# A change to a kernel

A Trainium2 kernel in Tile for eight cores. Each change is traced through the code before it is run; then its result is given, and at the end why.

## The inputs

From the reference program:

~~~python
kernel_name = 'mk_conv_seq_d1_conv_nhwc256_f00ea6'
~~~

The reference program's inputs, by name, type and shape, before any split over the cores:

~~~text
x: bfloat16 [16, 64, 64, 256]
L0_conv_qkv_w: bfloat16 [256, 768]
L0_conv_qkv_b: bfloat16 [768]
L0_conv_proj_w: bfloat16 [256, 256]
L0_conv_proj_b: bfloat16 [256]
L0_conv_n1_w: bfloat16 [256]
L0_conv_n1_b: bfloat16 [256]
L0_conv_n2_w: bfloat16 [256]
L0_conv_n2_b: bfloat16 [256]
L0_conv_mlp_w1: bfloat16 [256, 512]
L0_conv_mlp_b1: bfloat16 [512]
L0_conv_mlp_w2: bfloat16 [512, 256]
L0_conv_mlp_b2: bfloat16 [256]
~~~

## The kernel

This version passes the check below.

~~~python
import numpy as np
import concourse.bass as bass
import concourse.tile as tile
from concourse import mybir
from concourse.libnrt import ArmIdentity
from concourse.kernels.custom_comms.operand import get_peer_info
BF = mybir.dt.bfloat16
F32 = mybir.dt.float32
U16 = mybir.dt.uint16
ACT = mybir.ActivationFunctionType
ALU = mybir.AluOpType
POOL = mybir.EngineType.Pool
SP = mybir.EngineType.SP
NARM = 512
Q0 = [0, 10, 19, 28, 37, 46, 55]
QN = [10, 9, 9, 9, 9, 9, 9]
K0 = [0, 9, 18, 27, 36, 45, 53]
GROUPS = [[0, 1, 2, 3], [4, 5, 6]]
STYPE = [0, 1, 1, 1, 1, 1, 2]
SCALE = 32 ** -0.5
BIG = -30000.0
def input_shard_spec():
    return {"x": (("core_a", "core_b", "hbm"), None, None, None)}
def _rel(s, i):
    return min(max(i - 1, 0), 61) - K0[s]
def _mask_tables():
    left = np.zeros((128, 128), np.float32)
    for r in range(9):
        for a in range(11):
            for b in range(11):
                if not (r <= a <= r + 2):
                    left[r, a * 11 + b] = BIG
                if not (r <= b <= r + 2):
                    left[9 + r, a * 11 + b] = BIG
    offs = {}
    cols = []
    o = 0
    for ty, s in ((0, 0), (1, 1), (2, 6)):
        for gi, g in enumerate(GROUPS):
            offs[(ty, gi)] = o
            for blk in g:
                for i in range(Q0[s], Q0[s] + QN[s]):
                    for j in range(Q0[blk], Q0[blk] + QN[blk]):
                        v = np.zeros(32, np.float32)
                        v[_rel(s, i)] = 1.0
                        v[9 + _rel(blk, j)] = 1.0
                        cols.append(v)
                        o += 1
    right = np.stack(cols, axis=1)
    l4 = np.zeros((128, 128), np.float32)
    r4 = np.zeros((128, o), np.float32)
    for g in range(4):
        l4[32 * g:32 * g + 32] = left[:32]
        r4[32 * g:32 * g + 32] = right
    return l4, r4, offs, o
def kernel(tc, ins, outs):
    nc = tc.nc
    I = {k.replace("L0_conv_", ""): v for k, v in ins.items()}
    x2d = I["x"].rearrange("b h w c -> (b h w) c")
    out2d = outs[0].rearrange("b h w c -> (b h w) c")
    l4, r4, moffs, mtot = _mask_tables()
    l4_d = nc.inline_tensor(l4, name="mask_left")
    r4_d = nc.inline_tensor(r4, name="mask_right")
    eye_d = nc.inline_tensor(np.eye(128, dtype=np.float32), name="eye128")
    log2pa = {}
    for k in range(NARM):
        a = ArmIdentity(k, n=NARM)
        log2pa[(a.node_id_4, a.logical)] = a.pa
    from contextlib import ExitStack
    es = ExitStack()
    with es:
        sb = lambda name, bufs: es.enter_context(tc.sbuf_pool(name=name, bufs=bufs))
        cp = sb("const", 1)
        xp = sb("xp", 2)
        hp = sb("hp", 2)
        ap = sb("ap", 1)
        qkp = sb("qkp", 2)
        vp = sb("vp", 2)
        pp = sb("pp", 2)
        rp = sb("rp", 2)
        tp = sb("tp", 2)
        gp = sb("gp", 2)
        op = sb("op", 2)
        sp = sb("sp", 2)
        psS = es.enter_context(tc.psum_pool(name="psS", bufs=1))
        psO = es.enter_context(tc.psum_pool(name="psO", bufs=1))
        psW = es.enter_context(tc.psum_pool(name="psW", bufs=2))
        xT = [xp.tile([128, 2, 4096], BF, name=f"xT{i}", tag="xT") for i in range(2)]
        def load(img):
            for j in range(4):
                nc.sync.dma_start_transpose(
                    xT[img][:, :, j * 1024:(j + 1) * 1024],
                    x2d[img * 4096 + j * 1024: img * 4096 + (j + 1) * 1024, :],
                )
        def const(shape, dt, name):
            return cp.tile(shape, dt, name=name)
        wqkv_raw = const([128, 2, 768], BF, "wqkv_raw")
        wqkv = const([128, 2, 768], BF, "wqkv")
        wp = const([128, 2, 256], BF, "wp")
        w1_raw = const([128, 2, 512], BF, "w1_raw")
        w1 = const([128, 2, 512], BF, "w1")
        w2 = const([128, 4, 256], BF, "w2")
        vecs = const([128, 18], BF, "vecs")
        vecf = const([128, 18], F32, "vecf")
        b2b = const([128, 2, 256], BF, "b2b")
        ident = const([128, 128], BF, "ident")
        ml = const([128, 128], BF, "ml")
        mr = const([128, mtot], BF, "mr")
        ones = const([128, 32], BF, "ones")
        half = const([128, 1], F32, "half")
        qkb = const([128, 4], F32, "qkb")
        pbe = const([128, 2], F32, "pbe")
        b1e = const([128, 4], F32, "b1e")
        vbb = const([128, 2], BF, "vbb")
        load(0)
        nc.scalar.dma_start(wqkv_raw[:], I["qkv_w"].rearrange("(k p) m -> p k m", p=128))
        nc.scalar.dma_start(wp[:], I["proj_w"].rearrange("(k p) m -> p k m", p=128))
        nc.scalar.dma_start(w1_raw[:], I["mlp_w1"].rearrange("(k p) m -> p k m", p=128))
        nc.scalar.dma_start(w2[:], I["mlp_w2"].rearrange("(k p) m -> p k m", p=128))
        with nc.allow_non_contiguous_dma("small vectors"):
            for nm, c, n in (("n1_w", 0, 2), ("n1_b", 2, 2), ("n2_w", 4, 2), ("n2_b", 6, 2), ("qkv_b", 8, 6), ("proj_b", 14, 2)):
                nc.scalar.dma_start(vecs[:, c:c + n], I[nm].rearrange("(m p) -> p m", p=128))
            b1c = const([128, 4], BF, "b1c")
            nc.scalar.dma_start(b1c[:], I["mlp_b1"].rearrange("(m p) -> p m", p=128))
            for t in range(2):
                nc.scalar.dma_start(b2b[:, t, :], I["mlp_b2"][:].partition_broadcast(128))
        nc.gpsimd.dma_start(ident[:], eye_d[:])
        nc.gpsimd.dma_start(ml[:], l4_d[:])
        nc.gpsimd.dma_start(mr[:], r4_d[:])
        nc.vector.memset(ones[:], 1.0)
        nc.vector.memset(half[:], 0.5)
        nc.vector.tensor_copy(vecf[:, 0:16], vecs[:, 0:16])
        for k in range(2):
            nc.vector.tensor_scalar(wqkv[:, k, :], wqkv_raw[:, k, :], vecf[:, k:k + 1], None, op0=ALU.mult)
            nc.vector.tensor_scalar(w1[:, k, :], w1_raw[:, k, :], vecf[:, 4 + k:5 + k], None, op0=ALU.mult)
        for m in range(6):
            pb = psW.tile([128, 512], F32, name="pw", tag="w")
            for k in range(2):
                nc.tensor.matmul(pb[:, 0:1], wqkv_raw[:, k, m * 128:(m + 1) * 128], vecs[:, 2 + k:3 + k], start=(k == 0), stop=(k == 1))
            if m < 4:
                nc.vector.tensor_tensor(qkb[:, m:m + 1], pb[:, 0:1], vecf[:, 8 + m:9 + m], op=ALU.add)
            else:
                nc.vector.tensor_tensor(vbb[:, m - 4:m - 3], pb[:, 0:1], vecf[:, 8 + m:9 + m], op=ALU.add)
        for m in range(2):
            pb = psW.tile([128, 512], F32, name="pw", tag="w")
            for k in range(2):
                nc.tensor.matmul(pb[:, 0:1], wp[:, k, m * 128:(m + 1) * 128], vbb[:, k:k + 1], start=(k == 0), stop=(k == 1))
            nc.vector.tensor_tensor(pbe[:, m:m + 1], pb[:, 0:1], vecf[:, 14 + m:15 + m], op=ALU.add)
        for m in range(4):
            pb = psW.tile([128, 512], F32, name="pw", tag="w")
            for k in range(2):
                nc.tensor.matmul(pb[:, 0:1], w1_raw[:, k, m * 128:(m + 1) * 128], vecs[:, 6 + k:7 + k], start=(k == 0), stop=(k == 1))
            nc.vector.tensor_tensor(b1e[:, m:m + 1], pb[:, 0:1], b1c[:, m:m + 1], op=ALU.add)
        def asinh(dst, src, t0, n):
            x = src[:, :, t0:t0 + n]
            u = tp.tile([128, 2, 512], F32, name="u", tag="u")
            L = tp.tile([128, 2, 512], BF, name="L", tag="L")
            sg = tp.tile([128, 2, 512], BF, name="sg", tag="sg")
            uu = u[:, :, :n]
            nc.scalar.activation(uu, x, ACT.Square)
            nc.vector.tensor_scalar(uu, uu, 1.0, None, op0=ALU.add)
            nc.gpsimd.tensor_tensor(uu, uu, half[:, 0:1].unsqueeze(2).to_broadcast([128, 2, n]), op=ALU.pow)
            nc.vector.tensor_scalar(sg[:, :, :n].bitcast(U16), x.bitcast(U16), 0x7FFF, None, op0=ALU.bitwise_and)
            nc.vector.tensor_tensor(uu, sg[:, :, :n], uu, op=ALU.add)
            nc.scalar.activation(L[:, :, :n], uu, ACT.Ln)
            sg = tp.tile([128, 2, 512], BF, name="sg2", tag="sg2")
            nc.vector.tensor_scalar(sg[:, :, :n].bitcast(U16), x.bitcast(U16), 0x8000, 0x3F80, op0=ALU.bitwise_and, op1=ALU.bitwise_or)
            nc.gpsimd.tensor_tensor(dst[:, :, t0:t0 + n], L[:, :, :n], sg[:, :, :n], op=ALU.mult)
        def qkv(h1, s):
            Kt = qkp.tile([128, 2, 7, 121], BF, name="Kt", tag="K")
            Qt = qkp.tile([128, 2, 640], BF, name="Qt", tag="Q")
            Vt = vp.tile([128, 7, 256], BF, name="Vt", tag="V")
            Wt = qkp.tile([128, 2, 7, 121], BF, name="Wt", tag="W")
            h1v = h1[:].rearrange("p k (r c) -> p k r c", c=64)
            for k in range(2):
                for b in range(7):
                    nc.gpsimd.tensor_copy(Wt[:, k, b, :].rearrange("p (r c) -> p r c", c=11),
                                          h1v[:, k, K0[s]:K0[s] + 11, K0[b]:K0[b] + 11])
            nq = QN[s] * 64
            hn = nq // 2
            for hh in range(2):
                for b0, nb in ((0, 4), (4, 3)):
                    ps = psW.tile([128, 512], F32, name="pw", tag="w")
                    for k in range(2):
                        nc.tensor.matmul(ps[:, :nb * 121], wqkv[:, k, (2 + hh) * 128:(3 + hh) * 128],
                                         Wt[:, k, b0:b0 + nb, :].rearrange("p b t -> p (b t)"), start=(k == 0), stop=(k == 1))
                    nc.vector.tensor_scalar(Kt[:, hh, b0:b0 + nb, :].rearrange("p b t -> p (b t)"), ps[:, :nb * 121], qkb[:, 2 + hh:3 + hh], None, op0=ALU.add)
                for j in range(2):
                    ps = psW.tile([128, 512], F32, name="pw", tag="w")
                    t0 = Q0[s] * 64 + j * hn
                    for k in range(2):
                        nc.tensor.matmul(ps[:, :hn], wqkv[:, k, hh * 128:(hh + 1) * 128], h1[:, k, t0:t0 + hn], start=(k == 0), stop=(k == 1))
                    nc.vector.tensor_scalar(Qt[:, hh, j * hn:(j + 1) * hn], ps[:, :hn], qkb[:, hh:hh + 1], None, op0=ALU.add)
            for b0 in range(0, 7, 2):
                nb = min(2, 7 - b0)
                ps = psW.tile([128, 512], F32, name="pw", tag="w")
                for b in range(nb):
                    for k in range(2):
                        nc.tensor.matmul(ps[:121, b * 256:(b + 1) * 256], Wt[:, k, b0 + b, :], wqkv[:, k, 512:768], start=(k == 0), stop=(k == 1))
                nc.vector.tensor_copy(Vt[:121, b0:b0 + nb, :], ps[:121, :nb * 256].rearrange("p (b c) -> p b c", b=nb))
            return Qt, Kt, Vt
        def attn(A, s, QKV):
            Qt, Kt, Vt = QKV
            nr = QN[s]
            Qv = Qt[:].rearrange("p h (r c) -> p h r c", c=64)
            Av = A[:].rearrange("p h (r c) -> p h r c", c=64)
            for gi, grp in enumerate(GROUPS):
                offs = {}
                o = 0
                for b in grp:
                    offs[b] = o
                    o += nr * QN[b]
                n = o
                mo = moffs[(STYPE[s], gi)]
                for hh in range(2):
                    S = psS.tile([128, 4, 512], F32, name="S", tag="S")
                    for g in range(4):
                        nc.tensor.matmul(S[:121, g, :n], ml[32 * g:32 * g + 18, :121], mr[32 * g:32 * g + 18, mo:mo + n],
                                         start=True, stop=False, tile_position=(32 * g, 0))
                    for b in grp:
                        w = QN[b]
                        for g in range(4):
                            nc.tensor.matmul(S[:121, g, offs[b]:offs[b] + nr * w],
                                             Kt[32 * g:32 * g + 32, hh, b, :],
                                             Qv[32 * g:32 * g + 32, hh, 0:nr, Q0[b]:Q0[b] + w],
                                             start=False, stop=(b == grp[-1]), tile_position=(32 * g, 0))
                    P = pp.tile([128, 4, 370], BF, name="P", tag="P")
                    nc.scalar.activation(P[:121, :, :n], S[:121, :, :n], ACT.Exp, scale=SCALE)
                    O = psO.tile([128, 512], F32, name="O", tag="O")
                    D = psO.tile([128, 512], F32, name="D", tag="D")
                    for g in range(4):
                        nc.tensor.matmul(D[32 * g:32 * g + 32, :n], ones[:121, :32], P[:121, g, :n],
                                         start=True, stop=True, tile_position=(0, 32 * g))
                    for b in grp:
                        w = QN[b]
                        for g in range(4):
                            nc.tensor.matmul(O[32 * g:32 * g + 32, offs[b]:offs[b] + nr * w],
                                             Vt[:121, b, hh * 128 + 32 * g:hh * 128 + 32 * g + 32],
                                             P[:121, g, offs[b]:offs[b] + nr * w],
                                             start=True, stop=True, tile_position=(0, 32 * g))
                    r = rp.tile([128, 370], F32, name="r", tag="r")
                    nc.scalar.activation(r[:, :n], D[:, :n], ACT.Ln)
                    nc.scalar.activation(r[:, :n], r[:, :n], ACT.Exp, scale=-1.0)
                    lo = 0
                    if gi == 0:
                        lo = nr * 10
                        nc.vector.tensor_tensor(Av[:, hh, Q0[s]:Q0[s] + nr, 0:10],
                                                O[:, :lo].rearrange("p (r c) -> p r c", c=10),
                                                r[:, :lo].rearrange("p (r c) -> p r c", c=10), op=ALU.mult)
                    c0 = 10 if gi == 0 else 37
                    nc.vector.tensor_tensor(
                        Av[:, hh, Q0[s]:Q0[s] + nr, c0:c0 + 27].rearrange("p r (b c) -> p b r c", c=9),
                        O[:, lo:n].rearrange("p (b r c) -> p b r c", b=3, c=9),
                        r[:, lo:n].rearrange("p (b r c) -> p b r c", b=3, c=9), op=ALU.mult)
        def proj(A, xt, t0):
            for m in range(2):
                ps = psW.tile([128, 512], F32, name="pw", tag="w")
                for hh in range(2):
                    nc.tensor.matmul(ps[:], wp[:, hh, m * 128:(m + 1) * 128], A[:, hh, t0:t0 + 512], start=(hh == 0), stop=(hh == 1))
                nc.vector.scalar_tensor_tensor(xt[:, m, t0:t0 + 512], ps[:], pbe[:, m:m + 1], xt[:, m, t0:t0 + 512], op0=ALU.add, op1=ALU.add)
        def mlp(img, h2, xt, t0):
            G = gp.tile([128, 4, 512], BF, name="G", tag="G")
            S = psS.tile([128, 4, 512], F32, name="S", tag="S")
            for m in range(4):
                for k in range(2):
                    nc.tensor.matmul(S[:, m, :], w1[:, k, m * 128:(m + 1) * 128], h2[:, k, t0:t0 + 512], start=(k == 0), stop=(k == 1))
                nc.scalar.activation(G[:, m, :], S[:, m, :], ACT.Gelu, bias=b1e[:, m:m + 1])
            for j in range(2):
                ps = psW.tile([128, 512], F32, name="pw", tag="w")
                for t in range(2):
                    for k in range(4):
                        nc.tensor.matmul(ps[:, t * 256:(t + 1) * 256], G[:, k, j * 256 + t:j * 256 + 256:2], w2[:, k, :], start=(k == 0), stop=False)
                    for c in range(2):
                        nc.tensor.matmul(ps[:, t * 256 + c * 128:t * 256 + (c + 1) * 128],
                                         xt[:, c, t0 + j * 256 + t:t0 + j * 256 + 256:2], ident[:], start=False, stop=(c == 1))
                ot = op.tile([128, 512], BF, name="ot", tag="ot")
                nc.vector.tensor_tensor(ot[:], ps[:], b2b[:].rearrange("p t c -> p (t c)"), op=ALU.add)
                send(img, t0 + j * 256, ot)
        def send(img, tok, ot):
            st = sp.tile([128, 7, 512], BF, name="st", tag="st")
            dst = lambda q: out2d[(q * 2 + img) * 4096 + tok:(q * 2 + img) * 4096 + tok + 256, :].rearrange("(p t) c -> p (t c)", t=2)
            with tc.collective(replica_groups=[list(range(8))], shared_outs=[st[:]], sems=1, alternate_barrier_sems=True) as cc:
                sem = cc.sems[0]
                for arm in tc.SwitchCoreId([POOL, SP], n=NARM):
                    r = arm.logical % 8
                    base = arm.logical - r
                    root = log2pa[(arm.node_id_4, base)]
                    if r != 0:
                        pi = get_peer_info(arm.pa, root)
                        cc.remote_dma(st[:, r - 1, :], ot[:], remote_sem=sem, pid=pi.peer_pid,
                                      routing_id=pi.peer_routing_id, dma_engine_mask=pi.peer_dma_mask)
                    else:
                        tot = sum(bin(get_peer_info(log2pa[(arm.node_id_4, base + q)], arm.pa).peer_dma_mask).count("1") for q in range(1, 8))
                        cc.wait_entry_barrier(synchronizes=[st[:]])
                        cc.wait_inc(sem, tot, acquire=[st[:]])
                        nc.sync.dma_start(dst(0), ot[:])
                        for q in range(1, 8):
                            nc.sync.dma_start(dst(q), st[:, q - 1, :])
        h1 = [None, None]
        def front(img):
            h1[img] = hp.tile([128, 2, 4096], BF, name=f"h1_{img}", tag="h")
            for j in range(8):
                asinh(h1[img], xT[img], j * 512, 512)
        def attention(img):
            A = ap.tile([128, 2, 4096], BF, name=f"A{img}", tag="A")
            for s in range(7):
                attn(A, s, qkv(h1[img], s))
            return A
        def back(img, A):
            h2 = hp.tile([128, 2, 4096], BF, name=f"h2_{img}", tag="h")
            for j in range(8):
                proj(A, xT[img], j * 512)
                asinh(h2, xT[img], j * 512, 512)
            nc.scalar.preload_act_table_set("gelu_and_others")
            for j in range(8):
                mlp(img, h2, xT[img], j * 512)
        SET = "natural_log_exp_and_others"
        nc.scalar.preload_act_table_set(SET)
        front(0)
        load(1)
        A = attention(0)
        front(1)
        back(0, A)
        nc.scalar.preload_act_table_set(SET)
        A = attention(1)
        back(1, A)
~~~

## The check

Each version is built for the chip and then run in the instruction-level simulator with its race detector on. The run must end, and the outputs must be finite and agree with the reference within bounds. A version can fail by a data race, a semaphore race, a deadlock, NaN or inf, wrong values, a read of memory that it has not written, or a refusal by the build. The simulator fills memory that was never written with NaN and refuses most reads of bytes that still belong to an earlier tile. Tile gives a tile its slot at its first write; tiles of one tag take their slots in the order in which the code first writes them, while other ready work may be reordered; a deadlock over slots is found when the kernel is built. The race detector takes semaphore waits and drains, with what follows from them, as order. Queue order serves between TensorE's matmuls and transposes, except in the row-tile case below; on another engine it does not order a compute instruction's write after an earlier compute instruction's read, whatever the distance. It also counts as data races, when nothing orders them, two engines on one PSUM bank and 32-partition quadrant, reads included; two matmuls from different row tiles of one tiling mode into one bank and quadrant; and two Pool instructions in which different Q7 cores both read or both write the same 16 partitions, the cores being counted from each operand's start partition. A wait on an engine's compute instruction covers its earlier compute instructions. Most reads of SBUF or PSUM bytes last written under another tensor's name are refused, padding included.

## Change 1, to the kernel above

~~~diff
--- before.py
+++ after.py
@@ -12,9 +12,9 @@
 POOL = mybir.EngineType.Pool
 SP = mybir.EngineType.SP
 NARM = 512
-Q0 = [0, 10, 19, 28, 37, 46, 55]
-QN = [10, 9, 9, 9, 9, 9, 9]
-K0 = [0, 9, 18, 27, 36, 45, 53]
+Q0 = [0, 9, 18, 27, 36, 45, 54]
+QN = [9, 9, 9, 9, 9, 9, 10]
+K0 = [0, 8, 17, 26, 35, 44, 53]
 GROUPS = [[0, 1, 2, 3], [4, 5, 6]]
 STYPE = [0, 1, 1, 1, 1, 1, 2]
 SCALE = 32 ** -0.5
@@ -70,212 +70,252 @@
     es = ExitStack()
     with es:
         sb = lambda name, bufs: es.enter_context(tc.sbuf_pool(name=name, bufs=bufs))
+        es.enter_context(tc.manual_schedule(engines={mybir.EngineType.Activation}))
         cp = sb("const", 1)
-        xp = sb("xp", 2)
-        hp = sb("hp", 2)
-        ap = sb("ap", 1)
+        xp = sb("xp", 16)
+        hp = sb("hp", 3)
+        h2p = sb("h2p", 4)
         qkp = sb("qkp", 2)
+        wp_ = sb("wp_", 1)
         vp = sb("vp", 2)
         pp = sb("pp", 2)
         rp = sb("rp", 2)
         tp = sb("tp", 2)
-        gp = sb("gp", 2)
+        gp = sb("gp", 4)
         op = sb("op", 2)
         sp = sb("sp", 2)
         psS = es.enter_context(tc.psum_pool(name="psS", bufs=1))
         psO = es.enter_context(tc.psum_pool(name="psO", bufs=1))
         psW = es.enter_context(tc.psum_pool(name="psW", bufs=2))
-        xT = [xp.tile([128, 2, 4096], BF, name=f"xT{i}", tag="xT") for i in range(2)]
+        xT = [[xp.tile([128, 2, 512], BF, name=f"xT{i}_{j}", tag="xT") for j in range(8)] for i in range(2)]
         def load(img):
-            for j in range(4):
-                nc.sync.dma_start_transpose(
-                    xT[img][:, :, j * 1024:(j + 1) * 1024],
-                    x2d[img * 4096 + j * 1024: img * 4096 + (j + 1) * 1024, :],
-                )
+            for j in range(8):
+                nc.sync.dma_start_transpose(xT[img][j][:], x2d[img * 4096 + j * 512: img * 4096 + (j + 1) * 512, :])
         def const(shape, dt, name):
             return cp.tile(shape, dt, name=name)
-        wqkv_raw = const([128, 2, 768], BF, "wqkv_raw")
+        wqkv_raw = gp.tile([128, 2, 768], BF, name="wqkv_raw", tag="G")
+        w1_raw = gp.tile([128, 2, 512], BF, name="w1_raw", tag="G")
         wqkv = const([128, 2, 768], BF, "wqkv")
         wp = const([128, 2, 256], BF, "wp")
-        w1_raw = const([128, 2, 512], BF, "w1_raw")
         w1 = const([128, 2, 512], BF, "w1")
         w2 = const([128, 4, 256], BF, "w2")
         vecs = const([128, 18], BF, "vecs")
         vecf = const([128, 18], F32, "vecf")
+        b1c = const([128, 4], BF, "b1c")
         b2b = const([128, 2, 256], BF, "b2b")
         ident = const([128, 128], BF, "ident")
         ml = const([128, 128], BF, "ml")
         mr = const([128, mtot], BF, "mr")
         ones = const([128, 32], BF, "ones")
-        half = const([128, 1], F32, "half")
-        qkb = const([128, 4], F32, "qkb")
+        qkb = const([128, 2], F32, "qkb")
         pbe = const([128, 2], F32, "pbe")
         b1e = const([128, 4], F32, "b1e")
         vbb = const([128, 2], BF, "vbb")
+        SET = "natural_log_exp_and_others"
         load(0)
-        nc.scalar.dma_start(wqkv_raw[:], I["qkv_w"].rearrange("(k p) m -> p k m", p=128))
-        nc.scalar.dma_start(wp[:], I["proj_w"].rearrange("(k p) m -> p k m", p=128))
-        nc.scalar.dma_start(w1_raw[:], I["mlp_w1"].rearrange("(k p) m -> p k m", p=128))
-        nc.scalar.dma_start(w2[:], I["mlp_w2"].rearrange("(k p) m -> p k m", p=128))
+        nc.scalar.preload_act_table_set(SET)
         with nc.allow_non_contiguous_dma("small vectors"):
+            nc.scalar.dma_start(wqkv_raw[:], I["qkv_w"].rearrange("(k p) m -> p k m", p=128))
             for nm, c, n in (("n1_w", 0, 2), ("n1_b", 2, 2), ("n2_w", 4, 2), ("n2_b", 6, 2), ("qkv_b", 8, 6), ("proj_b", 14, 2)):
                 nc.scalar.dma_start(vecs[:, c:c + n], I[nm].rearrange("(m p) -> p m", p=128))
-            b1c = const([128, 4], BF, "b1c")
-            nc.scalar.dma_start(b1c[:], I["mlp_b1"].rearrange("(m p) -> p m", p=128))
+            nc.gpsimd.dma_start(ml[:], l4_d[:])
+            nc.gpsimd.dma_start(mr[:], r4_d[:])
+            nc.gpsimd.dma_start(ident[:], eye_d[:])
+            nc.sync.dma_start(wp[:], I["proj_w"].rearrange("(k p) m -> p k m", p=128))
+            nc.sync.dma_start(w1_raw[:], I["mlp_w1"].rearrange("(k p) m -> p k m", p=128))
+            nc.sync.dma_start(w2[:], I["mlp_w2"].rearrange("(k p) m -> p k m", p=128))
+            nc.sync.dma_start(b1c[:], I["mlp_b1"].rearrange("(m p) -> p m", p=128))
             for t in range(2):
-                nc.scalar.dma_start(b2b[:, t, :], I["mlp_b2"][:].partition_broadcast(128))
-        nc.gpsimd.dma_start(ident[:], eye_d[:])
-        nc.gpsimd.dma_start(ml[:], l4_d[:])
-        nc.gpsimd.dma_start(mr[:], r4_d[:])
+                nc.sync.dma_start(b2b[:, t, :], I["mlp_b2"][:].partition_broadcast(128))
+        load(1)
         nc.vector.memset(ones[:], 1.0)
-        nc.vector.memset(half[:], 0.5)
         nc.vector.tensor_copy(vecf[:, 0:16], vecs[:, 0:16])
         for k in range(2):
             nc.vector.tensor_scalar(wqkv[:, k, :], wqkv_raw[:, k, :], vecf[:, k:k + 1], None, op0=ALU.mult)
-            nc.vector.tensor_scalar(w1[:, k, :], w1_raw[:, k, :], vecf[:, 4 + k:5 + k], None, op0=ALU.mult)
-        for m in range(6):
+        def fold_bias(dst, w, m, src, add):
             pb = psW.tile([128, 512], F32, name="pw", tag="w")
             for k in range(2):
-                nc.tensor.matmul(pb[:, 0:1], wqkv_raw[:, k, m * 128:(m + 1) * 128], vecs[:, 2 + k:3 + k], start=(k == 0), stop=(k == 1))
-            if m < 4:
-                nc.vector.tensor_tensor(qkb[:, m:m + 1], pb[:, 0:1], vecf[:, 8 + m:9 + m], op=ALU.add)
-            else:
-                nc.vector.tensor_tensor(vbb[:, m - 4:m - 3], pb[:, 0:1], vecf[:, 8 + m:9 + m], op=ALU.add)
-        for m in range(2):
-            pb = psW.tile([128, 512], F32, name="pw", tag="w")
+                nc.tensor.matmul(pb[:, 0:1], w[:, k, m * 128:(m + 1) * 128], src[k], start=(k == 0), stop=(k == 1))
+            nc.vector.tensor_tensor(dst, pb[:, 0:1], add, op=ALU.add)
+        def fold1():
+            n1b = [vecs[:, 2 + k:3 + k] for k in range(2)]
+            for m in range(2):
+                fold_bias(qkb[:, m:m + 1], wqkv_raw, m, n1b, vecf[:, 8 + m:9 + m])
+            for m in range(2):
+                fold_bias(vbb[:, m:m + 1], wqkv_raw, 4 + m, n1b, vecf[:, 12 + m:13 + m])
+        def fold2():
             for k in range(2):
-                nc.tensor.matmul(pb[:, 0:1], wp[:, k, m * 128:(m + 1) * 128], vbb[:, k:k + 1], start=(k == 0), stop=(k == 1))
-            nc.vector.tensor_tensor(pbe[:, m:m + 1], pb[:, 0:1], vecf[:, 14 + m:15 + m], op=ALU.add)
-        for m in range(4):
-            pb = psW.tile([128, 512], F32, name="pw", tag="w")
-            for k in range(2):
-                nc.tensor.matmul(pb[:, 0:1], w1_raw[:, k, m * 128:(m + 1) * 128], vecs[:, 6 + k:7 + k], start=(k == 0), stop=(k == 1))
-            nc.vector.tensor_tensor(b1e[:, m:m + 1], pb[:, 0:1], b1c[:, m:m + 1], op=ALU.add)
-        def asinh(dst, src, t0, n):
-            x = src[:, :, t0:t0 + n]
-            u = tp.tile([128, 2, 512], F32, name="u", tag="u")
-            L = tp.tile([128, 2, 512], BF, name="L", tag="L")
-            sg = tp.tile([128, 2, 512], BF, name="sg", tag="sg")
-            uu = u[:, :, :n]
-            nc.scalar.activation(uu, x, ACT.Square)
-            nc.vector.tensor_scalar(uu, uu, 1.0, None, op0=ALU.add)
-            nc.gpsimd.tensor_tensor(uu, uu, half[:, 0:1].unsqueeze(2).to_broadcast([128, 2, n]), op=ALU.pow)
-            nc.vector.tensor_scalar(sg[:, :, :n].bitcast(U16), x.bitcast(U16), 0x7FFF, None, op0=ALU.bitwise_and)
-            nc.vector.tensor_tensor(uu, sg[:, :, :n], uu, op=ALU.add)
-            nc.scalar.activation(L[:, :, :n], uu, ACT.Ln)
-            sg = tp.tile([128, 2, 512], BF, name="sg2", tag="sg2")
-            nc.vector.tensor_scalar(sg[:, :, :n].bitcast(U16), x.bitcast(U16), 0x8000, 0x3F80, op0=ALU.bitwise_and, op1=ALU.bitwise_or)
-            nc.gpsimd.tensor_tensor(dst[:, :, t0:t0 + n], L[:, :, :n], sg[:, :, :n], op=ALU.mult)
-        def qkv(h1, s):
+                nc.vector.tensor_scalar(w1[:, k, :], w1_raw[:, k, :], vecf[:, 4 + k:5 + k], None, op0=ALU.mult)
+            for m in range(2):
+                fold_bias(pbe[:, m:m + 1], wp, m, [vbb[:, k:k + 1] for k in range(2)], vecf[:, 14 + m:15 + m])
+            for m in range(4):
+                fold_bias(b1e[:, m:m + 1], w1_raw, m, [vecs[:, 6 + k:7 + k] for k in range(2)], b1c[:, m:m + 1])
+        class Asinh:
+            def __init__(self, dst, src, before=None):
+                self.dst, self.src, self.before = dst, src, before
+            def prep(self):
+                if self.before:
+                    self.before()
+                self.u = tp.tile([128, 2, 512], F32, name="u", tag="u")
+                nc.gpsimd.tensor_tensor(self.u[:], self.src[:], self.src[:], op=ALU.mult)
+            def p1(self):
+                u, x = self.u, self.src
+                nc.scalar.activation(u[:], u[:], ACT.Ln, bias=1.0)
+                nc.scalar.activation(u[:], u[:], ACT.Exp, scale=0.5)
+                sg = tp.tile([128, 2, 512], BF, name="sg", tag="sg")
+                nc.vector.tensor_scalar(sg[:].bitcast(U16), x[:].bitcast(U16), 0x7FFF, None, op0=ALU.bitwise_and)
+                nc.vector.tensor_tensor(u[:], sg[:], u[:], op=ALU.add)
+            def p2(self):
+                u, x = self.u, self.src
+                sg = tp.tile([128, 2, 512], BF, name="sg", tag="sg")
+                d = self.dst
+                L = tp.tile([128, 2, 512], BF, name="L", tag="L")
+                nc.scalar.activation(L[:], u[:], ACT.Ln)
+                nc.vector.tensor_scalar(sg[:].bitcast(U16), x[:].bitcast(U16), 0x8000, 0x3F80, op0=ALU.bitwise_and, op1=ALU.bitwise_or)
+                v = lambda t: t[:].rearrange("p k (r c) -> p k r c", c=64)
+                nc.gpsimd.tensor_tensor(d, v(L), v(sg), op=ALU.mult)
+        big = lambda nm: hp.tile([128, 64, 2, 64], BF, name=nm, tag="h")
+        h1 = [None, None]
+        A = [None, None]
+        H2 = {}
+        G = {}
+        def a1(img, j):
+            return Asinh(h1[img][:, 8 * j:8 * j + 8].rearrange("p r k c -> p k r c"), xT[img][j])
+        def proj(img, j):
+            for m in range(2):
+                ps = psW.tile([128, 512], F32, name="pw", tag="w")
+                for hh in range(2):
+                    nc.tensor.matmul(ps[:].rearrange("p (r c) -> p r c", c=64), wp[:, hh, m * 128:(m + 1) * 128],
+                                     A[img][:, 8 * j:8 * j + 8, hh, :], start=(hh == 0), stop=(hh == 1))
+                xt = xT[img][j]
+                nc.vector.scalar_tensor_tensor(xt[:, m, :], ps[:], pbe[:, m:m + 1], xt[:, m, :], op0=ALU.add, op1=ALU.add)
+        def a2(img, j):
+            H2[img, j] = h = h2p.tile([128, 2, 512], BF, name=f"h2_{img}_{j}", tag="h2")
+            return Asinh(h[:].rearrange("p k (r c) -> p k r c", c=64), xT[img][j], before=lambda: proj(img, j))
+        def qkv(img, s):
+            hv = h1[img]
             Kt = qkp.tile([128, 2, 7, 121], BF, name="Kt", tag="K")
             Qt = qkp.tile([128, 2, 640], BF, name="Qt", tag="Q")
             Vt = vp.tile([128, 7, 256], BF, name="Vt", tag="V")
-            Wt = qkp.tile([128, 2, 7, 121], BF, name="Wt", tag="W")
-            h1v = h1[:].rearrange("p k (r c) -> p k r c", c=64)
-            for k in range(2):
-                for b in range(7):
-                    nc.gpsimd.tensor_copy(Wt[:, k, b, :].rearrange("p (r c) -> p r c", c=11),
-                                          h1v[:, k, K0[s]:K0[s] + 11, K0[b]:K0[b] + 11])
-            nq = QN[s] * 64
-            hn = nq // 2
-            for hh in range(2):
-                for b0, nb in ((0, 4), (4, 3)):
-                    ps = psW.tile([128, 512], F32, name="pw", tag="w")
-                    for k in range(2):
-                        nc.tensor.matmul(ps[:, :nb * 121], wqkv[:, k, (2 + hh) * 128:(3 + hh) * 128],
-                                         Wt[:, k, b0:b0 + nb, :].rearrange("p b t -> p (b t)"), start=(k == 0), stop=(k == 1))
-                    nc.vector.tensor_scalar(Kt[:, hh, b0:b0 + nb, :].rearrange("p b t -> p (b t)"), ps[:, :nb * 121], qkb[:, 2 + hh:3 + hh], None, op0=ALU.add)
-                for j in range(2):
-                    ps = psW.tile([128, 512], F32, name="pw", tag="w")
-                    t0 = Q0[s] * 64 + j * hn
-                    for k in range(2):
-                        nc.tensor.matmul(ps[:, :hn], wqkv[:, k, hh * 128:(hh + 1) * 128], h1[:, k, t0:t0 + hn], start=(k == 0), stop=(k == 1))
-                    nc.vector.tensor_scalar(Qt[:, hh, j * hn:(j + 1) * hn], ps[:, :hn], qkb[:, hh:hh + 1], None, op0=ALU.add)
-            for b0 in range(0, 7, 2):
-                nb = min(2, 7 - b0)
+            Wt = wp_.tile([128, 2, 7, 121], BF, name="Wt", tag="W")
+            work = []
+            def window(b):
+                nc.gpsimd.tensor_copy(Wt[:, :, b, :].rearrange("p k (r c) -> p k r c", c=11),
+                                      hv[:, K0[s]:K0[s] + 11, :, K0[b]:K0[b] + 11].rearrange("p r k c -> p k r c"))
+            def kproj(hh, b0, nb):
+                ps = psW.tile([128, 512], F32, name="pw", tag="w")
+                for k in range(2):
+                    nc.tensor.matmul(ps[:, :nb * 121], wqkv[:, k, (2 + hh) * 128:(3 + hh) * 128],
+                                     Wt[:, k, b0:b0 + nb, :].rearrange("p b t -> p (b t)"), start=(k == 0), stop=(k == 1))
+                nc.vector.tensor_copy(Kt[:, hh, b0:b0 + nb, :].rearrange("p b t -> p (b t)"), ps[:, :nb * 121])
+            def qproj(hh, r0, nr):
+                ps = psW.tile([128, 512], F32, name="pw", tag="w")
+                for k in range(2):
+                    nc.tensor.matmul(ps[:, :nr * 64].rearrange("p (r c) -> p r c", c=64), wqkv[:, k, hh * 128:(hh + 1) * 128],
+                                     hv[:, Q0[s] + r0:Q0[s] + r0 + nr, k, :], start=(k == 0), stop=(k == 1))
+                nc.vector.tensor_scalar(Qt[:, hh, r0 * 64:(r0 + nr) * 64], ps[:, :nr * 64], qkb[:, hh:hh + 1], None, op0=ALU.add)
+            def vproj(b0, nb):
                 ps = psW.tile([128, 512], F32, name="pw", tag="w")
                 for b in range(nb):
                     for k in range(2):
                         nc.tensor.matmul(ps[:121, b * 256:(b + 1) * 256], Wt[:, k, b0 + b, :], wqkv[:, k, 512:768], start=(k == 0), stop=(k == 1))
                 nc.vector.tensor_copy(Vt[:121, b0:b0 + nb, :], ps[:121, :nb * 256].rearrange("p (b c) -> p b c", b=nb))
-            return Qt, Kt, Vt
-        def attn(A, s, QKV):
-            Qt, Kt, Vt = QKV
-            nr = QN[s]
-            Qv = Qt[:].rearrange("p h (r c) -> p h r c", c=64)
-            Av = A[:].rearrange("p h (r c) -> p h r c", c=64)
-            for gi, grp in enumerate(GROUPS):
-                offs = {}
+            def w4():
+                for b in range(7):
+                    window(b)
+            n2 = QN[s] - 5
+            work = [w4,
+                    lambda: (qproj(0, 0, 5), qproj(0, 5, n2)),
+                    lambda: (kproj(0, 0, 4), kproj(0, 4, 3)),
+                    lambda: (vproj(0, 2), vproj(2, 2)),
+                    lambda: (vproj(4, 2), vproj(6, 1)),
+                    lambda: (qproj(1, 0, 5), qproj(1, 5, n2)),
+                    lambda: (kproj(1, 0, 4), kproj(1, 4, 3))]
+            return (Qt, Kt, Vt), work
+        class HG:
+            def __init__(self, img, s, gi, hh, QKV):
+                self.img, self.s, self.gi, self.hh = img, s, gi, hh
+                self.Qt, self.Kt, self.Vt = QKV
+                self.grp = GROUPS[gi]
+                self.nr = QN[s]
+                self.offs = {}
                 o = 0
-                for b in grp:
-                    offs[b] = o
-                    o += nr * QN[b]
-                n = o
-                mo = moffs[(STYPE[s], gi)]
-                for hh in range(2):
-                    S = psS.tile([128, 4, 512], F32, name="S", tag="S")
+                for b in self.grp:
+                    self.offs[b] = o
+                    o += self.nr * QN[b]
+                self.n = o
+            def scores(self):
+                n, nr, hh, offs = self.n, self.nr, self.hh, self.offs
+                mo = moffs[(STYPE[self.s], self.gi)]
+                Qv = self.Qt[:].rearrange("p h (r c) -> p h r c", c=64)
+                self.S = S = psS.tile([128, 4, 512], F32, name="S", tag="S")
+                for g in range(4):
+                    nc.tensor.matmul(S[:121, g, :n], ml[32 * g:32 * g + 18, :121], mr[32 * g:32 * g + 18, mo:mo + n],
+                                     start=True, stop=False, tile_position=(32 * g, 0))
+                for b in self.grp:
+                    w = QN[b]
                     for g in range(4):
-                        nc.tensor.matmul(S[:121, g, :n], ml[32 * g:32 * g + 18, :121], mr[32 * g:32 * g + 18, mo:mo + n],
-                                         start=True, stop=False, tile_position=(32 * g, 0))
-                    for b in grp:
-                        w = QN[b]
-                        for g in range(4):
-                            nc.tensor.matmul(S[:121, g, offs[b]:offs[b] + nr * w],
-                                             Kt[32 * g:32 * g + 32, hh, b, :],
-                                             Qv[32 * g:32 * g + 32, hh, 0:nr, Q0[b]:Q0[b] + w],
-                                             start=False, stop=(b == grp[-1]), tile_position=(32 * g, 0))
-                    P = pp.tile([128, 4, 370], BF, name="P", tag="P")
-                    nc.scalar.activation(P[:121, :, :n], S[:121, :, :n], ACT.Exp, scale=SCALE)
-                    O = psO.tile([128, 512], F32, name="O", tag="O")
-                    D = psO.tile([128, 512], F32, name="D", tag="D")
+                        nc.tensor.matmul(S[:121, g, offs[b]:offs[b] + nr * w],
+                                         self.Kt[32 * g:32 * g + 32, hh, b, :],
+                                         Qv[32 * g:32 * g + 32, hh, 0:nr, Q0[b]:Q0[b] + w],
+                                         start=False, stop=(b == self.grp[-1]), tile_position=(32 * g, 0))
+            def exp(self):
+                n = self.n
+                self.P = P = pp.tile([128, 4, 360], BF, name="P", tag="P")
+                nc.scalar.activation(P[:121, :, :n], self.S[:121, :, :n], ACT.Exp, scale=SCALE)
+            def pv(self):
+                n, nr, hh, offs, P = self.n, self.nr, self.hh, self.offs, self.P
+                self.O = O = psO.tile([128, 512], F32, name="O", tag="O")
+                self.D = D = psO.tile([128, 512], F32, name="D", tag="D")
+                for g in range(4):
+                    nc.tensor.matmul(D[32 * g:32 * g + 32, :n], ones[:121, :32], P[:121, g, :n],
+                                     start=True, stop=True, tile_position=(0, 32 * g))
+                for b in self.grp:
+                    w = QN[b]
                     for g in range(4):
-                        nc.tensor.matmul(D[32 * g:32 * g + 32, :n], ones[:121, :32], P[:121, g, :n],
+                        nc.tensor.matmul(O[32 * g:32 * g + 32, offs[b]:offs[b] + nr * w],
+                                         self.Vt[:121, b, hh * 128 + 32 * g:hh * 128 + 32 * g + 32],
+                                         P[:121, g, offs[b]:offs[b] + nr * w],
                                          start=True, stop=True, tile_position=(0, 32 * g))
-                    for b in grp:
-                        w = QN[b]
-                        for g in range(4):
-                            nc.tensor.matmul(O[32 * g:32 * g + 32, offs[b]:offs[b] + nr * w],
-                                             Vt[:121, b, hh * 128 + 32 * g:hh * 128 + 32 * g + 32],
-                                             P[:121, g, offs[b]:offs[b] + nr * w],
-                                             start=True, stop=True, tile_position=(0, 32 * g))
-                    r = rp.tile([128, 370], F32, name="r", tag="r")
-                    nc.scalar.activation(r[:, :n], D[:, :n], ACT.Ln)
-                    nc.scalar.activation(r[:, :n], r[:, :n], ACT.Exp, scale=-1.0)
-                    lo = 0
-                    if gi == 0:
-                        lo = nr * 10
-                        nc.vector.tensor_tensor(Av[:, hh, Q0[s]:Q0[s] + nr, 0:10],
-                                                O[:, :lo].rearrange("p (r c) -> p r c", c=10),
-                                                r[:, :lo].rearrange("p (r c) -> p r c", c=10), op=ALU.mult)
-                    c0 = 10 if gi == 0 else 37
-                    nc.vector.tensor_tensor(
-                        Av[:, hh, Q0[s]:Q0[s] + nr, c0:c0 + 27].rearrange("p r (b c) -> p b r c", c=9),
-                        O[:, lo:n].rearrange("p (b r c) -> p b r c", b=3, c=9),
-                        r[:, lo:n].rearrange("p (b r c) -> p b r c", b=3, c=9), op=ALU.mult)
-        def proj(A, xt, t0):
-            for m in range(2):
-                ps = psW.tile([128, 512], F32, name="pw", tag="w")
-                for hh in range(2):
-                    nc.tensor.matmul(ps[:], wp[:, hh, m * 128:(m + 1) * 128], A[:, hh, t0:t0 + 512], start=(hh == 0), stop=(hh == 1))
-                nc.vector.scalar_tensor_tensor(xt[:, m, t0:t0 + 512], ps[:], pbe[:, m:m + 1], xt[:, m, t0:t0 + 512], op0=ALU.add, op1=ALU.add)
-        def mlp(img, h2, xt, t0):
-            G = gp.tile([128, 4, 512], BF, name="G", tag="G")
+            def norm(self):
+                n, nr, hh, s, O = self.n, self.nr, self.hh, self.s, self.O
+                r = rp.tile([128, 360], F32, name="r", tag="r")
+                nc.scalar.activation(r[:, :n], self.D[:, :n], ACT.Ln)
+                nc.scalar.activation(r[:, :n], r[:, :n], ACT.Exp, scale=-1.0)
+                rows = A[self.img][:, Q0[s]:Q0[s] + nr, hh]
+                runs = [(0, 4)] if self.gi == 0 else [(4, 2), (6, 1)]
+                for b0, nb in runs:
+                    w, lo = QN[b0], self.offs[b0]
+                    hi = lo + nb * nr * w
+                    src = lambda t: t[:, lo:hi].rearrange("p (b r c) -> p b r c", b=nb, c=w)
+                    nc.vector.tensor_tensor(rows[:, :, Q0[b0]:Q0[b0] + nb * w].rearrange("p r (b c) -> p b r c", c=w),
+                                            src(O), src(r), op=ALU.mult)
+        def mlp1(img, j):
+            g = gp.tile([128, 4, 512], BF, name="G", tag="G")
             S = psS.tile([128, 4, 512], F32, name="S", tag="S")
+            h2 = H2[img, j]
             for m in range(4):
                 for k in range(2):
-                    nc.tensor.matmul(S[:, m, :], w1[:, k, m * 128:(m + 1) * 128], h2[:, k, t0:t0 + 512], start=(k == 0), stop=(k == 1))
-                nc.scalar.activation(G[:, m, :], S[:, m, :], ACT.Gelu, bias=b1e[:, m:m + 1])
-            for j in range(2):
-                ps = psW.tile([128, 512], F32, name="pw", tag="w")
-                for t in range(2):
-                    for k in range(4):
-                        nc.tensor.matmul(ps[:, t * 256:(t + 1) * 256], G[:, k, j * 256 + t:j * 256 + 256:2], w2[:, k, :], start=(k == 0), stop=False)
-                    for c in range(2):
-                        nc.tensor.matmul(ps[:, t * 256 + c * 128:t * 256 + (c + 1) * 128],
-                                         xt[:, c, t0 + j * 256 + t:t0 + j * 256 + 256:2], ident[:], start=False, stop=(c == 1))
-                ot = op.tile([128, 512], BF, name="ot", tag="ot")
-                nc.vector.tensor_tensor(ot[:], ps[:], b2b[:].rearrange("p t c -> p (t c)"), op=ALU.add)
-                send(img, t0 + j * 256, ot)
+                    nc.tensor.matmul(S[:, m, :], w1[:, k, m * 128:(m + 1) * 128], h2[:, k, :], start=(k == 0), stop=(k == 1))
+                nc.scalar.activation(g[:, m, :], S[:, m, :], ACT.Gelu, bias=b1e[:, m:m + 1])
+            G[img, j] = g
+        def gelu_batch(img, js):
+            nc.scalar.preload_act_table_set("gelu_and_others")
+            for j in js:
+                mlp1(img, j)
+            nc.scalar.preload_act_table_set(SET)
+        def mlp2(img, j, i):
+            g, xt = G[img, j], xT[img][j]
+            ps = psW.tile([128, 512], F32, name="pw", tag="w")
+            for t in range(2):
+                for k in range(4):
+                    nc.tensor.matmul(ps[:, t * 256:(t + 1) * 256], g[:, k, i * 256 + t:i * 256 + 256:2], w2[:, k, :], start=(k == 0), stop=False)
+                for c in range(2):
+                    nc.tensor.matmul(ps[:, t * 256 + c * 128:t * 256 + (c + 1) * 128],
+                                     xt[:, c, i * 256 + t:i * 256 + 256:2], ident[:], start=False, stop=(c == 1))
+            ot = op.tile([128, 512], BF, name="ot", tag="ot")
+            nc.vector.tensor_tensor(ot[:], ps[:], b2b[:].rearrange("p t c -> p (t c)"), op=ALU.add)
+            send(img, j * 512 + i * 256, ot)
         def send(img, tok, ot):
             st = sp.tile([128, 7, 512], BF, name="st", tag="st")
             dst = lambda q: out2d[(q * 2 + img) * 4096 + tok:(q * 2 + img) * 4096 + tok + 256, :].rearrange("(p t) c -> p (t c)", t=2)
@@ -296,31 +336,121 @@
                         nc.sync.dma_start(dst(0), ot[:])
                         for q in range(1, 8):
                             nc.sync.dma_start(dst(q), st[:, q - 1, :])
-        h1 = [None, None]
-        def front(img):
-            h1[img] = hp.tile([128, 2, 4096], BF, name=f"h1_{img}", tag="h")
-            for j in range(8):
-                asinh(h1[img], xT[img], j * 512, 512)
-        def attention(img):
-            A = ap.tile([128, 2, 4096], BF, name=f"A{img}", tag="A")
-            for s in range(7):
-                attn(A, s, qkv(h1[img], s))
-            return A
-        def back(img, A):
-            h2 = hp.tile([128, 2, 4096], BF, name=f"h2_{img}", tag="h")
-            for j in range(8):
-                proj(A, xT[img], j * 512)
-                asinh(h2, xT[img], j * 512, 512)
-            nc.scalar.preload_act_table_set("gelu_and_others")
-            for j in range(8):
-                mlp(img, h2, xT[img], j * 512)
-        SET = "natural_log_exp_and_others"
-        nc.scalar.preload_act_table_set(SET)
-        front(0)
-        load(1)
-        A = attention(0)
-        front(1)
-        back(0, A)
-        nc.scalar.preload_act_table_set(SET)
-        A = attention(1)
-        back(1, A)
+        class Fill:
+            def __init__(self, units):
+                self.todo = [*units]
+                self.half = False
+                self.ready = False
+            def step(self):
+                if not self.todo:
+                    return
+                unit = self.todo[0]
+                if not self.half:
+                    if not self.ready:
+                        unit.prep()
+                    unit.p1()
+                    self.half = True
+                    self.ready = False
+                    if len(self.todo) > 1:
+                        self.todo[1].prep()
+                        self.ready = True
+                else:
+                    unit.p2()
+                    self.half = False
+                    self.todo.pop(0)
+            def add(self, units):
+                first = not self.todo
+                self.todo += units
+                if self.todo and not self.ready and not (self.half and len(self.todo) < 2):
+                    self.todo[1 if self.half else 0].prep()
+                    self.ready = True
+            def drain(self, n=99):
+                while self.todo and n:
+                    self.step()
+                    n -= 1
+        fill = Fill([])
+        h1[0] = big("h1_0")
+        fill.add([a1(0, 0), a1(0, 1), a1(0, 2)])
+        fill.drain(1)
+        fold1()
+        fill.drain()
+        A[0] = big("A0")
+        h1[1] = big("h1_1")
+        units = {}
+        for s in range(5):
+            units[s] = [(a1, 0, s + 3)]
+            units[7 + s] = [(a1, 1, s + 3)]
+        units[5] = [(a1, 1, 0), (a1, 1, 1)]
+        units[6] = [(a1, 1, 2)]
+        units[7] += [(a2, 0, 0)]
+        units[8] += [(a2, 0, 1), (a2, 0, 2)]
+        units[9] += [(a2, 0, 3)]
+        units[10] += [(a2, 0, 4)]
+        units[11] += [(a2, 0, 5), (a2, 0, 6)]
+        units[12] = [(a2, 0, 7)]
+        units[13] = []
+        gelu_after = {9: (0, range(0, 4)), 12: (0, range(4, 8))}
+        pieces = {10: [(0, 0, 0), (0, 0, 1), (0, 1, 0)], 11: [(0, 1, 1), (0, 2, 0), (0, 2, 1)],
+                  12: [(0, 3, 0), (0, 3, 1)], 13: [(0, 4, 0), (0, 4, 1), (0, 5, 0), (0, 5, 1)]}
+        nxt, work = qkv(0, 0)
+        for w in work:
+            w()
+        hgs = []
+        prev = None
+        cur = [HG(0, 0, gi, hh, nxt) for hh in range(2) for gi in range(2)]
+        cur[0].scores()
+        for g in range(14):
+            img, s = divmod(g, 7)
+            if g == 7:
+                A[1] = big("A1")
+                fold2()
+            if g + 1 < 14:
+                nxt, work = qkv(*divmod(g + 1, 7))
+                work[0]()
+                work = work[1:]
+                after = [HG(*divmod(g + 1, 7), gi, hh, nxt) for hh in range(2) for gi in range(2)]
+            else:
+                work, after = [], []
+            fill.add([f(a, b) for f, a, b in units[g]])
+            steps = 2 * len(units[g])
+            pcs = [*pieces.get(g, [])]
+            wq = [*work]
+            for i in range(4):
+                hg = cur[i]
+                hg.exp()
+                if i < 3:
+                    cur[i + 1].scores()
+                elif after:
+                    while wq:
+                        wq.pop(0)()
+                    if g not in gelu_after:
+                        after[0].scores()
+                if prev:
+                    prev.norm()
+                hg.pv()
+                prev = hg
+                for _ in range(2):
+                    if wq and i < 3:
+                        wq.pop(0)()
+                if pcs:
+                    mlp2(*pcs.pop(0))
+                k = (steps * (i + 1)) // 4 - (steps * i) // 4
+                fill.drain(k)
+            cur = after
+            if g in gelu_after:
+                im, js = gelu_after[g]
+                gelu_batch(im, js)
+                after[0].scores()
+        prev.norm()
+        mlp2(0, 6, 0)
+        mlp2(0, 6, 1)
+        mlp2(0, 7, 0)
+        mlp2(0, 7, 1)
+        last = None
+        for js in (range(0, 2), range(2, 5), range(5, 8)):
+            fill.add([a2(1, j) for j in js])
+            fill.drain()
+            gelu_batch(1, js)
+            for j in js:
+                mlp2(1, j, 0)
+                mlp2(1, j, 1)
~~~

### Trace

1. Hunks in order.
 - `Q0/QN/K0`: the ten-wide block moves from first to last. This touches the mask tables, `moffs`, and every window and query slice.
 - Pools: `manual_schedule` for Activation; xT as 16 tiles of [128,2,512]; tag "h" with 3 slots; "h2" 4; "W" 1; "G" 4, shared with `wqkv_raw` and `w1_raw`.
 - Setup: DMAs are redistributed, `load(1)` is early, `half` is gone, the K bias is gone, and folding becomes `fold1`/`fold2`.
 - `Asinh` is split into prep/p1/p2, with sqrt as Exp(0.5·Ln(u+1)).
 - h1 and A are laid out [128, row, half, col].
 - `HG` holds scores/exp/pv/norm; `mlp1` and `mlp2` are separate.
 - A driver interleaves everything over g = 0..13.

2. Geometry. Does `_rel` stay within 0..8?
 - s=0: i=0..8 gives 0,0,1..7.
 - s=1: i=9..17 gives 8..16 minus 8, so 0..8. s=5: 44..52 minus 44.
 - s=6: i=54..63 gives 53..61 (62 clipped) minus 53, so 0..8. The last K window is 53..63, inside 64.
 - Group widths: 9·36=324 and 9·28=252 for s<6; 360 and 280 for s=6. P and r have 360 columns and a PSUM bank 512. mtot = 576+576+640 = 1792.
 - Types 0, 1, 2 still stand for s=0, middle, 6. The sizes fit.

3. Coverage of A. `runs = [(0, 4)]` writes columns 0..35; `[(4, 2), (6, 1)]` writes 36..53 and 54..63 with w=10. Rows: nine each for s=0..5, then 54..63. Every element of A is written by the norms.

4. h1 rows before windows. `work[0]()` for block g+1 runs before the units of g are emitted, so does it read unwritten rows?
 - Before the loop, chunks 0..2 give rows 0..23; qkv(0,0) needs 0..10.
 - g=0: s=1 needs 8..18. g=1: 17..27, with chunk 3 (24..31) done in g=0. g=3: 35..45, chunk 5 done through row 47. g=5: 53..63, chunk 7 done in g=4.
 - Image 1: g=6 needs 0..10, and `units[5]` gave rows 0..15. g=7 needs 8..18, and `units[6]` gave up to 23. g=12 needs 53..63; chunk 7 is in `units[11]`.
 - `steps = 2 * len(units[g])`, and the four k values sum to it, so `todo` empties in each g. No row is read early.

5. Fill state. Three units: add preps 0; step p1(0), prep(1); p2(0) pops; p1(1) with `ready` true, prep(2). At the end `half` and `ready` are False. "u" needs two live tiles, and the third comes after p2(0) has been emitted. "sg": each p1's user is emitted before the slot returns. Two slots suffice.

6. A before proj. At g=7 the last norm of image 0 is still pending. `units[7]` starts with a1(1,3); a2(0,0)'s prep, hence `proj(0,0)`, reads rows 0..7, all from s=0. The pending norm is emitted in g=7, i=0, far ahead of a2(0,7) in g=12. Image 1's proj runs after the final `prev.norm()`. `pbe` comes from `fold2()` at g=7, before any proj.

7. Tag "h": h1_0, A0, h1_1, A1 in three slots. A1 is first written by a norm at g=7, i=1. h1_0's last readers are qkv(0,6), emitted in g=5. The slot is free by then.

8. Tag "G": the raw weights hold two slots until `fold1` and `fold2`. Batch 0..3 comes at the end of g=9, after both. Batch 4..7 follows g=12; pieces in g=10..12 emit all eight `mlp2` of j=0..3. g=13 and the tail finish 4..7 before image 1. The last batches are 2, 3, 3, each consumed before the next. "h2" holds four, then 2/3/3, each read by `mlp1` first.

9. PSUM: S 4 banks, O and D 2, psW 2, total 8.
 - S: `hg.exp()` precedes the next scores. For g=9 and 12, `after[0].scores()` waits behind `gelu_batch`, so S runs exp, mlp1 ×4, scores.
 - O/D with one slot: `prev.norm()` precedes `hg.pv()`.
 - Row tiles g write their own bank `S[:121, g]`, so two row tiles never share one. The Trainium skill's page on PSUM says a `first_mm` clears bits for bank and quadrant: in O each block is a complete group on disjoint columns, and in `vproj` the first b finishes before the next start.

10. Deadlock. Activation is fixed to code order; does any ACT instruction need something emitted later? exp(i+1) needs scores(i+1), emitted before it. wq has six pieces, two per i for i=0..2, so Kt and Qt of g+1 exist before `after[0].scores()` at i=3. Norm's Ln needs D from the previous pv. p1's Ln needs the Pool multiply of prep. Gelu needs h2. Every producer and every slot release precedes its user in code, so code order itself is a legal execution. "W" with one slot: kproj(1) of block g is emitted in g-1, before the windows of g+1.

11. Space: xp 32768, hp 49152, h2 8192, K/Q/W/V 22452, P/r 8640, tp 16384, gp 16384, op/sp 16384, constants near 14000. The sum is near 184000 bytes, well under 208 KiB.

12. Operands. Windows and `dst` have partition plus three free dims, as the old norm had. The Pool square reads SBUF bf16 and writes fp32 SBUF; no Pool operand is in PSUM, and all start at partition 0, so Q7 cores do not cross. `Qt` 10·64=640 holds n2=5. `bias=1.0` is an immediate on ACT.

13. Values. Dropping the K bias adds q·b equally to all keys of a query, so softmax cancels it. exp(0.5·ln(1+x²)) is sqrt(1+x²); the Trainium skill's ScalarE page gives exp error up to 165 ULP, about 2e-5, below bf16. u is at least about 1, so Ln is finite. Ln and Exp share the preloaded set, and Gelu is bracketed by preloads in fixed ACT order.

14. Collective: `send` is unchanged; each `mlp2` emits one in the same order on all cores. Pool and SP may stall on the root, but peers' sends do not depend on root's later compute. Transposes are all issued at the start, and Tile keeps them apart from remote sends.

15. Weighing: no fault found. The riskiest new access is the A1 write into h1_0's slot, closed by qkv(0,6) being emitted at g=5; next is the early window read, closed by the `units` table. The unprinted part, the body of `manual_schedule`, leaves some doubt. The forecast is that the version should pass.

Verdict before the run: it passes the check (chance of passing: 77 in 100).

### Result

The version passed the check.

## Why change 1 passed

A near version deadlocked:

~~~text
concourse.bass_interp.DeadlockException: Deadlock detected!
Tile S_3066 (needed by I-3067, InstMatmult from kernel.py::299) is waiting for a slot of tag 'S' (without tag= or offset=, a tile's tag is its name) of pool 'psS' (bufs=1); all of that tag's slots are held by S_3016.
If the tiles on a line above must be live at the same time, raise bufs= for their tag or give some of them another tag.
Core 0, ins I-3068, InstMatmult from kernel.py::299 deadlocked waiting for instruction I-3067, InstMatmult from kernel.py::299 to start in instruction I-3068
[cut]
~~~

From that version to this one:

~~~diff
--- before.py
+++ after.py
@@ -381,6 +381,6 @@
             units[s] = [(a1, 0, s + 3)]
             units[7 + s] = [(a1, 1, s + 3)]
-        units[5] = [(a1, 1, 0)]
-        units[6] = [(a1, 1, 1), (a1, 1, 2)]
+        units[5] = [(a1, 1, 0), (a1, 1, 1)]
+        units[6] = [(a1, 1, 2)]
         units[7] += [(a2, 0, 0)]
         units[8] += [(a2, 0, 1), (a2, 0, 2)]
@@ -424,5 +424,6 @@
                     while wq:
                         wq.pop(0)()
-                    after[0].scores()
+                    if g not in gelu_after:
+                        after[0].scores()
                 if prev:
                     prev.norm()
@@ -440,4 +441,5 @@
                 im, js = gelu_after[g]
                 gelu_batch(im, js)
+                after[0].scores()
         prev.norm()
         mlp2(0, 6, 0)
~~~

The tightest place is tag 'S': `psS` has `bufs=1`, and `HG.scores` and `mlp1` both take that slot. A slot comes back only when the last reader of its tile has run: for a score tile `hg.exp()`, for an `mlp1` tile the Gelu activations. Both run on Activation, which `manual_schedule` appears to hold to code order (its body is not printed).

This version keeps `if g not in gelu_after:` before `after[0].scores()` and calls the scores after `gelu_batch(im, js)`. So around g=9 and g=12 the slot goes exp, `mlp1` four times, then the next scores, and each release precedes the next first write in code.

The near version ran `after[0].scores()` always, before the batch. The score tile then held the only slot until the next block's exp, while `mlp1` needed that slot for a Gelu that comes before that exp on Activation. The message fits: S_3066, first needed by I-3067, waits while S_3016 holds the slot. The two versions agree up to line 381, and line 299, counted from the hunk headers, is the matmul of `mlp1`, so S_3066 is an `mlp1` tile. S_3016 lies fifty numbers earlier, too far to be a neighbouring `mlp1` tile, since one `mlp1` emits only twelve instructions; it is the early score tile, and the first such batch follows g=9. The one-slot rule is in the message; the order is in the code. That build gave no program.

The other lines that differ, `units[5]` and `units[6]`, touch no S tile and have no part in this message. They mend a separate fault: with only chunk 0 of image 1 in `units[5]`, `work[0]()` at g=6 would copy rows 0..10 of `h1_1` when only rows 0..7 had been written, which is the read that step 4 checks.

The trace in hindsight. The forecast was right. Step 9 decided it: "`after[0].scores()` waits behind `gelu_batch`" is the order whose reversal deadlocked, and step 10 gives the general reason, that every slot release precedes its user in code.

Step 15 ranks the A1 write into h1_0's slot as the riskiest access; that is sound, yet the near version's run shows the S order was the break point.

Step 10 rested on unprinted lines: the body of `manual_schedule`. Step 14 assumed how the entry barrier stalls. In the simulator the pass settles that these build and run here; it says nothing of the chip.

To carry over. When an engine is held to code order and two kinds of work share a one-slot PSUM tag, list the tag's first writes and releasing reads in code order; no tile may be written early if its releasing read comes after another user's.
